# A change to a kernel

A Trainium2 kernel in raw Bass. Each change is traced through the code before it is run; then its result is given, and at the end why.

## The inputs

From the reference program:

~~~python
kernel_name = 'mk_perceiver_d1_seqx_r4_b5f8c8'
~~~

The reference program's inputs, by name, type and shape:

~~~text
x: float32 [64, 32, 256]
ctx_768: float32 [64, 257, 192]
L0_xattn_Wq: float32 [256, 256]
L0_xattn_bq: float32 [256]
L0_xattn_Wk: float32 [192, 256]
L0_xattn_bk: float32 [256]
L0_xattn_Wv: float32 [192, 256]
L0_xattn_bv: float32 [256]
L0_xattn_Wo: float32 [256, 256]
L0_xattn_bo: float32 [256]
L0_attn_W: float32 [256, 256]
L0_attn_proj: float32 [256]
L0_attn_concat_w: float32 [256, 512]
L0_attn_concat_b: float32 [256]
L0_ffn_Wg: float32 [8, 256]
L0_ffn_W1: float32 [8, 1024, 256]
L0_ffn_b1: float32 [8, 1024]
L0_ffn_Wo: float32 [256, 512]
L0_ffn_bo: float32 [256]
~~~

## The kernel

This version passes the check below. Parts that the changes do not touch are left out, as marked.

~~~python
from contextlib import ExitStack
import numpy as np
import concourse.bass as bass
from concourse import mybir
ALU = mybir.AluOpType
ACT = mybir.ActivationFunctionType
AX = mybir.AxisListType
F32 = mybir.dt.float32
F32R = mybir.dt.float32r
F16 = mybir.dt.float16
I32 = mybir.dt.int32
T, NQ, C, CK, NK = 64, 32, 256, 192, 257
NKP = 258
VH = 17
NT = T * NQ
NTILE = NT // 128
# ... lines 17 to 19 left out
E, HF = 8, 512
# ... lines 21 to 24 left out
C_ID = 0
# ... lines 26 to 31 left out
C_ONE = 498
# ... lines 33 to 35 left out
C_END = 659
# ... lines 37 to 59 left out
def head_order():
    j, half, hh, gl, dd = np.meshgrid(*(np.arange(n) for n in (2, 2, 2, 2, 16)), indexing="ij")
    return (half * 128 + (2 * j + gl) * 32 + hh * 16 + dd).reshape(-1)
def build(nc, d, out, vx_d, w1_d, y_d, g_d):
    ctx = ExitStack()
    with ctx:
        def sem(name):
            return ctx.enter_context(nc.semaphore(name))
# ... lines 68 to 73 left out
        def put(name, shape, dt=F32):
            size = 2 if dt == F16 else 4
            for n in shape[1:]:
                size *= n
            size = -(-size // 32) * 32
            at, end = top[0]
            assert at + size <= end, (name, at + size - end)
            top[0][0] += size
            return nc.alloc_sbuf_tensor_at(name, shape, dt, offset=at)
        area(0, 27)
        cst = put("cst", [128, C_END])
        xb = put("xb", [128, NTILE, C])
# ... lines 86 to 88 left out
        mv = put("mv", [128, NTILE, 2])
        rs = put("rs", [128, NTILE])
        epw = put("epw", [128, 2, NTILE])
        spare = put("spare", [128, 2, E])
        gl = put("gl", [128, NTILE, E])
        g8 = put("g8", [128, NTILE, E])
# ... lines 95 to 98 left out
        gs = put("gs", [128, 4, NTILE])
# ... lines 100 to 109 left out
        WgT = put("WgT", [128, 2, 32])
        ident = cst[:, C_ID:C_ID + 128]
# ... lines 112 to 220 left out
        with nc.Block() as block:
            @block.sync
            def _(sp):
# ... lines 224 to 228 left out
                sp.dma_start(cst[:, 0:C_MN], d["cst"][:, 0:C_MN]).then_inc(s_id, 16)
# ... lines 230 to 249 left out
                sp.dma_start(cst[:, C_MN:C_END], d["cst"][:, C_MN:C_END]).then_inc(s_c2, 16)
# ... lines 251 to 284 left out
                for j in range(3, NPAIR):
# ... lines 286 to 301 left out
                    if j == 3:
# ... lines 303 to 306 left out
                        sp.dma_start(WgT[:, :, :], d["WgT"].rearrange("(k p) n -> p k n", p=128)).then_inc(s_w2, 16)
# ... lines 308 to 318 left out
            def _(g):
# ... lines 320 to 324 left out
                def rstd(c):
# ... lines 326 to 329 left out
                    g.tensor_tensor(rs[:, k], mv[:, k, 1], epw[:, 0, k], ALU.add).then_inc(s_ep, 1)
                    g.wait_ge(s_ep, 3 + c)
                    g.tensor_tensor(rs[:, k], rs[:, k], epw[:, 1, k], ALU.pow).then_inc(s_rs, 1)
                    g.wait_ge(s_rs, c + 1)
                def wlow(n, h):
# ... lines 335 to 337 left out
                    g.tensor_tensor(lo[:, c], wA[:, n % 2, c], hi[:, c].bitcast(F32), ALU.subtract).then_inc(s_wsd, 1)
                    g.wait_ge(s_wsd, 2 * n + h + 1)
                rstd(0)
                def split(j, n):
# ... lines 342 to 354 left out
                    else:
                        g.wait_ge(s_lo, 2 * j + 1)
                        g.tensor_tensor(hA[64:128, b, 1, :, :], cx[64:128, b, 1, :, :],
                                        hA[64:128, b, 1, :, :].bitcast(F32), ALU.subtract).then_inc(s_lo, 1)
# ... lines 359 to 392 left out
                for i in range(T + 2):
# ... lines 394 to 408 left out
                    if i % 3 == 0 and 0 <= q < 2 * E:
                        g.wait_ge(w_h, q + 1)
                        g.tensor_tensor(whl[q % 2][:, 1, :], wst[q % 2][:, :], whl[q % 2][:, 0, :].bitcast(F32),
                                        ALU.subtract).then_inc(w_l, 1)
# ... lines 413 to 420 left out
                    if 49 <= i < 49 + NTILE:
                        m = i - 49
                        g.tensor_tensor(xb[:, m, :], xb[:, m, :], base[:, :], ALU.add).then_inc(s_xbb, 1)
                        g.wait_ge(s_xbb, m + 1)
            @block.vector
            def _(v):
                def stats(first, count):
                    for n in range(first, first + count):
                        v.bn_stats(st[:, n, :], xa[:, n, :]).then_inc(s_st, 1)
                    for n in range(first, first + count):
                        v.wait_ge(s_st, n + 1)
                        v.bn_aggr(mv[:, n, :], st[:, n, :]).then_inc(s_mv, 1)
# ... lines 433 to 436 left out
                def qevac(c):
                    for m in range(2):
                        v.wait_ge(s_q, 2 * c + m + 1)
                        v.tensor_scalar(qT[:, m, 512 * c:512 * c + 512], held("q", c, m)[:, :], bcol[:, m:m + 1], 0.25,
                                        ALU.add, ALU.mult).then_inc(s_qe, 1)
# ... lines 442 to 449 left out
                v.tensor_tensor(wL[:, :, :], wA[:, :, :], wH[:, :, :].bitcast(F32), ALU.subtract).then_inc(s_wl, 1)
# ... lines 451 to 457 left out
                def base_row():
                    v.wait_ge(s_c2, 16)
                    v.wait_ge(s_base, 1)
                    v.tensor_tensor(base[:, :], held("b")[:, 0:C], bcc[:, 0, :], ALU.add).then_inc(s_basee, 1)
# ... lines 462 to 478 left out
                def total(i):
# ... lines 480 to 483 left out
                    v.tensor_tensor(Os[:, i % 2, :, :].rearrange("p a b -> p (a b)"), pO[:, 0:4 * VH],
                                    tm[:, i % 2, :, :].rearrange("p a b -> p (a b)"), ALU.add).then_inc(s_oa, 1)
# ... lines 486 to 520 left out
            def _(a):
                def qchunk(c):
                    for k in range(2):
# ... lines 524 to 526 left out
                        a.activation(xnT[:, k, :], held("t", c, k)[:, :], ACT.Copy).then_inc(s_t0e, 1)
                def highs(j):
                    a.wait_ge(s_cx[j], 48)
                    for n in range(2):
                        a.activation(hA[:, j, n, :, :], cx[:, j, n, :, :], ACT.Copy).then_inc(s_hi, 1)
                a.wait_ge(s_fill, 1)
                a.activation(PT[:, 0, 1, 0, :], PT[:, 0, 0, 0, :], ACT.Copy).then_inc(s_fill, 1)
# ... lines 534 to 544 left out
                a.activation(wH[:, :, :], wA[:, :, :], ACT.Copy).then_inc(s_wh, 1)
# ... lines 546 to 571 left out
                for i in range(-1, T + 1):
# ... lines 573 to 588 left out
                    if i % 3 == 2 and 0 <= q < 2 * E:
# ... lines 590 to 592 left out
                        a.activation(whl[q % 2][:, 0, :], wst[q % 2][:, :], ACT.Copy).then_inc(w_h, 1)
                    if i in (9, 11, 29):
                        n = (9, 11, 29).index(i)
                        a.wait_ge([s_w2, s_w2, s_ws][n], [48, 48, 16][n])
                        a.activation(whalves(n)[0], wA[:, n % 2, :], ACT.Copy).then_inc(s_wsh, 1)
            @block.tensor
            def _(t):
# ... lines 600 to 605 left out
                def take(*key):
                    n = spot[key]
                    if n >= 3:
                        _, s, val = uses[n - 3]
                        t.wait_ge(s, val)
                    return B[4 + n % 3]
# ... lines 612 to 632 left out
                def kproj(i, m):
                    b = take("k", i, m)
# ... lines 635 to 638 left out
                def vproj(i):
                    b = take("v", i)
# ... lines 641 to 645 left out
                def scores(i):
# ... lines 647 to 650 left out
                    for g in range(4):
                        r = slice(32 * g, 32 * g + 32)
                        for m in range(2):
                            mm = t.matmul(B[g][64 * m:64 * m + 64, 0:NKP], QF[r, i % 2, m, :], kT[r, i % 2, m, :],
                                          start=True, stop=True, skip_group_check=True)
                        if g % 2:
                            mm.then_inc(s_s, 1)
                def transp(i, p):
                    b = take("p", i, p)
                    t.wait_ge(s_ex, 4 * i + 2 * p + 2)
                    for gg in range(2):
                        for c in range(2):
                            o = 256 * gg + 128 * c
                            mm = t.transpose(b[:, o:o + 128], Pm[:, i % 2, 2 * p + gg, 128 * c:128 * c + 128], ident)
                    mm.then_inc(s_t, 1)
                def weigh(i):
# ... lines 667 to 670 left out
                    for p in range(2):
                        t.wait_ge(s_pte[p], i + 1)
                        for gg in range(2):
                            g = 2 * p + gg
                            for c in range(2):
                                for h in range(4):
                                    r = slice(32 * h, 32 * h + 32)
                                    mm = t.matmul(pO[r, VH * g:VH * g + VH], PT[:, i % 2, p, 2 * gg + c, r],
                                                  Vs[:, i % 4, c, 4 * (h // 2) + g, h % 2, :], start=first,
                                                  stop=(c == 1), skip_group_check=True)
                                first = False
                    mm.then_inc(s_o, 1)
                def busy(n):
                    for _ in range(n):
                        t.matmul(B[0][:, :], cst[:, C_ONE:C_ONE + 128], cst[:, 0:512], start=True, stop=True,
                                 skip_group_check=True)
# ... lines 687 to 691 left out
                b = take("x")
# ... lines 693 to 697 left out
                def base_row():
                    t.wait_ge(s_c2, 16)
                    t.wait_ge(s_w3, 16 * 2)
                    b = take("b")
                    for k in range(2):
                        mm = t.matmul(b[:, 0:C], bcol[:, 4 + k:5 + k].broadcast_to([128, 128]), Wo[:, k, :],
# ... lines 704 to 738 left out
        yn = put("yn", [128, 4, C])
        gh = put("gh", [128, 2, 512])
        area(167, 187)
        hp = put("hp", [128, 2, 512])
        xn = put("xn", [128, 4, C])
# ... lines 744 to 749 left out
        nb = put("nb", [128, 2, NTILE])
# ... lines 751 to 760 left out
        ms = put("ms", [128, E])
        th = put("th", [128, E, 16])
        tb16 = put("tb16", [128, E, 16])
        tb0 = put("tb0", [128, 1])
        sel = put("sel", [128, 40])
# ... lines 766 to 772 stand in the diff
        bb = put("bb", [128, E, 1024])
        u_y = sem("u_y")
        u_x = sem("u_x")
        u_st = sem("u_st")
        u_mv = sem("u_mv")
        u_r = sem("u_r")
        u_rs = sem("u_rs")
        u_xn = sem("u_xn")
# ... lines 781 to 798 left out
        u_b2 = sem("u_b2")
        u_x3 = sem("u_x3")
# ... lines 801 to 808 left out
        f_st = sem("f_st")
        f_mv = sem("f_mv")
        f_r = sem("f_r")
        f_rs = sem("f_rs")
        f_yn = sem("f_yn")
# ... lines 814 to 827 stand in the diff
        w_b = sem("w_b")
        w_o = sem("w_o")
        m01 = cst[:, C_M01:C_M01 + 1]
        m10 = cst[:, C_M01 + 1:C_M01 + 2]
        uses = [(("y", c, h), u_x, 2 * c + h + 1) for c in range(2) for h in range(2)]
        for k in range(6):
# ... lines 834 to 850 left out
            if 0 <= k - 2 < 4:
                uses += [(("t3", k - 2, h), f_hi, 2 * (k - 2) + h + 1) for h in range(2)]
            if 0 <= c < 4:
                uses += [(("at", c), u_ate, c + 1)]
            if 0 <= k - 2 < 4:
                uses += [(("g", k - 2), f_gl, k - 1)]
# ... lines 857 to 866 stand in the diff
            if c == 0:
                t.wait_ge(u_i16, 3)
            t.wait_ge(u_mk, c + 1)
            t.wait_ge(u_cs, c + 1)
            t.matmul(b[:, 0:40].rearrange("p (n e) -> p n e", e=E), O16[:, :],
                     csum[:, c, 0:E].unsqueeze(1).broadcast_to([128, 5, E]), start=True, stop=False,
                     skip_group_check=True)
            for n in range(1, 5):
                t.matmul(b[:, E * n:40].rearrange("p (n e) -> p n e", e=E), O16[:, :], Mk[:, k:k + 5 - n, 0:E],
                         start=False, stop=False, skip_group_check=True)
            t.matmul(b[:, 0:32].rearrange("p (n e) -> p n e", e=E), U16[:, :], Mk[:, k:k + 4, 0:E],
                     start=False, stop=True, skip_group_check=True).then_inc(u_r2, 1)
        def slots(t, c):
            for k in range(2):
                t.wait_ge(u_ab, 2 * c + k + 1)
                for j in range(4 * k, 4 * k + 4):
                    mm = t.matmul(pI[:, 0:128], Bv[:, j, :], A16[:, j, :], start=(c == 0 and j == 0),
                                  stop=(c == 3 and j == 7), skip_group_check=True)
            mm.then_inc(u_iv, 1)
        def positions(v, link, c, b):
            k = slice(4 * c, 4 * c + 4)
            v.wait_ge(u_r2, c + 1)
            v.tensor_tensor(pr[:, :, :, :], oh[:, :, k, :],
                            b[:, 0:32].rearrange("p (n e) -> p n e", e=E).unsqueeze(1).broadcast_to([128, 2, 4, E]),
                            ALU.mult).then_inc(u_rk, 1)
            v.wait_ge(u_rk, c + 1)
            link(v.tensor_reduce(pf[:, :, k], pr[:, :, :, :], AX.X, ALU.add))
            link(v.tensor_copy(p8[:, :, :], pf[:, :, k]))
            link(v.tensor_scalar(rq[:, 0, :, :], p8[:, :, :], 127, None, ALU.bitwise_and))
            link(v.tensor_scalar(rq[:, 1, :, :], p8[:, :, :], 7, None, ALU.logical_shift_right))
            link(v.tensor_copy(rf[:, :, :, :], rq[:, :, :, :]))
            link(v.tensor_tensor(T16[:, :, :], i16[:, 0:16].unsqueeze(1).broadcast_to([128, 8, 16]),
                                 rf[:, 1, :, :].rearrange("p k j -> p (k j)").unsqueeze(2).broadcast_to([128, 8, 16]),
                                 ALU.is_equal))
        def marks(v, c):
            if c:
                v.wait_ge(u_iv, c)
            for k in range(2):
                v.tensor_tensor(Bv[:, 4 * k:4 * k + 4, :].rearrange("p j (e t) -> p j e t", t=16),
                                oht[:, k, :, :].unsqueeze(3).broadcast_to([128, 4, E, 16]),
                                T16[:, 4 * k:4 * k + 4, :].unsqueeze(2).broadcast_to([128, 4, E, 16]), ALU.mult)
                v.tensor_tensor(A16[:, 4 * k:4 * k + 4, :], i16[:, :].unsqueeze(1).broadcast_to([128, 4, 128]),
                                rf[:, 0, k, :].unsqueeze(2).broadcast_to([128, 4, 128]), ALU.is_equal).then_inc(u_ab, 1)
        with nc.Block() as block:
            @block.sync
            def _(sp):
                sp.wait_ge(s_ote, T)
                def load_expert(e):
# ... lines 915 to 922 stand in the diff
                    sp.wait_ge(w_s[p], 512)
                def load_bias(e):
                    sp.dma_start(bb[:, e, :], bcast(d["b1"][e], 128)).then_inc(w_b, 16)
                sp.dma_start(c2[:, :], d["c2"]).then_inc(u_c2, 16)
                for e in range(5):
# ... lines 928 to 930 left out
                sp.wait_ge(u_y, 8)
                load_expert(5)
                for c in range(3):
                    store_y(c)
                sp.wait_ge(u_o, 8)
# ... lines 936 to 942 stand in the diff
            def _(t):
                t.wait_ge(s_ote, T)
                t.wait_ge(s_w2, 48)
                t.wait_ge(s_wsd, 6)
                def take(*key):
                    n = place[key]
                    if n >= 7:
                        _, s, val = uses[n - 7]
                        t.wait_ge(s, val)
                    return B[n % 7]
                def attended(c):
                    for h in range(2):
                        b = take("y", c, h)
                        for jj in range(2):
                            j = 4 * c + 2 * h + jj
                            for m in range(2):
                                mm = t.matmul(b[:, C * jj:C * jj + C], OT[:, m, 128 * j:128 * j + 128], Wo[:, m, :],
                                              start=(m == 0), stop=(m == 1))
                        mm.then_inc(u_y, 1)
                def hidden(c):
                    t.wait_ge(u_tl, 2 * c + 2)
                    for m in range(2):
                        b = take("h", c, m)
                        e = 0
                        for h in range(2):
                            s = slice(128 * m, 128 * m + 128)
# ... lines 969 to 972 left out
                def turned(c):
                    for h in range(2):
                        b = take("t", c, h)
                        for j in range(4):
                            if c == 0 and j < 2:
                                t.wait_ge(u_xv, j + 1)
                            else:
                                t.wait_ge(u_xn, 4 * c + j - 1)
                            mm = t.transpose(b[:, 128 * j:128 * j + 128], xn[:, j, 128 * h:128 * h + 128], ident)
                        mm.then_inc(u_t, 1)
                def logits(c):
                    b = take("s", c)
                    for h in range(2):
                        t.wait_ge(u_he, 2 * c + h + 1)
                        for r in range(2):
                            mm = t.matmul(b[64 * r:64 * r + 64, 0:256].rearrange("p (j s) -> p j s", s=64),
                                          bcol[:, 6 + h:7 + h].broadcast_to([128, 64]),
                                          hp[:, h, :].rearrange("p (j r s) -> p j r s", r=2, s=64)[:, :, r, :],
                                          start=(h == 0), stop=(h == 1), skip_group_check=True)
                    mm.then_inc(u_sc, 1)
                def products(c):
                    for h in range(2):
                        b = take("Y", c, h)
                        e = 0
                        for jj in range(2):
                            s = slice(256 * h + 128 * jj, 256 * h + 128 * jj + 128)
                            for i in range(2):
                                for x, w in ((xTh, 0), (xTh, 1), (xTl, 0)):
                                    mm = t.matmul(b[:, C * jj:C * jj + C], x[:, c % 2, i, s], WcR[:, w, i, C:2 * C],
                                                  start=(e == 0), stop=(e == 11), skip_group_check=True)
                                    e += 1
                        mm.then_inc(u_yp, 1)
                def direct(c):
                    for h in range(2):
                        b = take("ay", c, h)
                        e = 0
                        for jj in range(2):
                            s = slice(256 * h + 128 * jj, 256 * h + 128 * jj + 128)
                            for i in range(2):
                                for x, w in ((xTh, 0), (xTh, 1), (xTl, 0)):
                                    t.matmul(b[:, C * jj:C * jj + C], x[:, c % 2, i, s], WcR[:, w, i, 0:C],
                                             start=(e == 0), stop=False, skip_group_check=True)
                                    e += 1
                def crossed(c):
                    b = take("at", c)
                    t.wait_ge(u_a, 2 * c + 2)
                    for j in range(4):
                        mm = t.transpose(b[:, 128 * j:128 * j + 128], Ab[:, j, :], ident)
                    mm.then_inc(u_at, 1)
                def mixed(c):
                    t.wait_ge(u_ate, c + 1)
                    t.wait_ge(u_yb, 2 * c + 2)
                    for h in range(2):
                        b = bank("ay", c, h)
                        for jj in range(2):
                            j = 2 * h + jj
                            mm = t.matmul(b[:, C * jj:C * jj + C], AT[:, j, :], Yv[:, j, :],
# ... lines 1030 to 1060 stand in the diff
                                 skip_group_check=True)
                attended(0)
                attended(1)
                for k in range(6):
                    c = k - 1
# ... lines 1066 to 1077 left out
                    if 0 <= k - 3 < 2:
                        rank(t, k - 3, take("r", k - 3))
                    if 0 <= c < 4:
                        direct(c)
                    if k == 5:
                        take("idle")
                        t.wait_ge(u_z, 8)
                        busy(2)
                        t.wait_ge(f_mv, 16)
                        busy(1)
                        rank(t, 2, take("r", 2))
                    if 0 <= k - 2 < 4:
                        lifted(k - 2)
                    if 0 <= c < 4:
                        crossed(c)
                    if 0 <= k - 2 < 4:
# ... lines 1094 to 1101 stand in the diff
                cnt = [0]
                def link(ins):
                    cnt[0] += 1
                    ins.then_inc(u_ch, 1)
                    v.wait_ge(u_ch, cnt[0])
                def bc(ap):
                    return ap.unsqueeze(2).broadcast_to([128, 4, E])
                def first(c):
                    for h in range(2):
                        v.wait_ge(u_y, 2 * c + h + 1)
                        j = 4 * c + 2 * h
                        v.tensor_tensor(xb[:, j:j + 2, :], bank("y", c, h)[:, :].rearrange("p (a c) -> p a c", a=2),
                                        xb[:, j:j + 2, :], ALU.add).then_inc(u_x, 1)
                    for j in range(4):
                        v.wait_ge(u_x, 2 * c + j // 2 + 1)
                        v.bn_stats(st[:, 4 * c + j, :], xb[:, 4 * c + j, :]).then_inc(u_st, 1)
                    for j in range(4 * c, 4 * c + 4):
                        v.wait_ge(u_st, j + 1)
                        v.bn_aggr(mv[:, j, :], st[:, j, :]).then_inc(u_mv, 1)
                def lowered(c):
                    if c >= 2:
                        v.wait_ge(u_o, 2 * (c - 1))
                    for h in range(2):
                        v.wait_ge(u_te, 2 * c + h + 1)
                        v.tensor_tensor(xTl[:, c % 2, h, :], bank("t", c, h)[:, :], xTh[:, c % 2, h, :].bitcast(F32),
                                        ALU.subtract).then_inc(u_tl, 1)
                def normed():
                    v.wait_ge(u_r, 2)
# ... lines 1130 to 1154 stand in the diff
                        if c:
                            v.wait_ge(u_o, 2 * c)
                        v.tensor_tensor(Yv[:, 2 * h:2 * h + 2, :], bank("Y", c, h)[:, :].rearrange("p (a c) -> p a c", a=2),
                                        bcc[:, 1, :].unsqueeze(1).broadcast_to([128, 2, C]), ALU.add).then_inc(u_yb, 1)
                def masked(c):
# ... lines 1160 to 1162 left out
                    v.tensor_tensor(L[:, :, :], bank("s", c)[:, 0:256].rearrange("p (j s) -> p j s", s=64),
                                    cst[:, C_MN:C_MN + 64].unsqueeze(1).broadcast_to([128, 4, 64]), ALU.add
# ... lines 1165 to 1167 left out
                def weighted(c):
                    v.wait_ge(u_ex, 4 * c + 4)
                    link(v.reciprocal(sm[:, 2, :], sm[:, 1, :]))
                    v.wait_ge(u_az, 1)
                    if c:
                        v.wait_ge(u_at, c)
                    for h in range(2):
                        r = slice(64 * h, 64 * h + 64)
# ... lines 1176 to 1182 stand in the diff
                        v.scalar_tensor_tensor(out=xb[:, j:j + 2, :],
                                               in0=zs[:, h, :].rearrange("p (a c) -> p a c", a=2), scalar=m01,
                                               in1=xb[:, j:j + 2, :], op0=ALU.mult, op1=ALU.add).then_inc(u_x3, 1)
                    for j in range(4 * c, 4 * c + 4):
                        v.wait_ge(u_x3, j // 2 + 1)
                        v.bn_stats(st[:, j, :], xb[:, j, :]).then_inc(f_st, 1)
                    for j in range(4 * c, 4 * c + 4):
                        v.wait_ge(f_st, j + 1)
# ... lines 1191 to 1199 stand in the diff
                    for j in range(4 * c, 4 * c + 4):
                        v.wait_ge(f_gt, 8 * c + j - 4 * c + 1)
                        v.max_index(gi[:, j, :], g8[:, j, :], gl[:, j, :]).then_inc(f_gt, 1)
                def chosen(c):
                    k = slice(4 * c, 4 * c + 4)
                    v.wait_ge(f_gt, 8 * c + 8)
                    link(v.tensor_copy(gs[:, 0:2, k], gi[:, k, 0:2].rearrange("p n a -> p a n")))
                    iot = cst[:, C_IOTA:C_IOTA + 8].unsqueeze(1).broadcast_to([128, 4, E])
                    v.tensor_tensor(oh[:, 0, k, :], iot, bc(gs[:, 0, k]), ALU.is_equal)
                    link(v.tensor_tensor(oh[:, 1, k, :], iot, bc(gs[:, 1, k]), ALU.is_equal))
                    v.tensor_tensor(Mk[:, k, 0:E], oh[:, 0, k, :], oh[:, 1, k, :], ALU.add).then_inc(u_mk, 1)
                    v.wait_ge(u_mk, c + 1)
                    v.tensor_tensor(oht[:, :, :, :], oh[:, :, k, :],
                                    cst[:, C_TOK + 4 * c:C_TOK + 4 * c + 4].unsqueeze(1).unsqueeze(3)
                                    .broadcast_to([128, 2, 4, E]), ALU.mult)
                    if c < 3:
                        link(v.tensor_reduce(ms[:, :], Mk[:, k, 0:E].rearrange("p n e -> p e n"), AX.X, ALU.add))
                        v.tensor_tensor(csum[:, c + 1, 0:E], csum[:, c, 0:E], ms[:, :], ALU.add).then_inc(u_cs, 1)
                v.wait_ge(s_ote, T)
                v.wait_ge(s_w2, 48)
                v.wait_ge(s_xbb, NTILE)
                v.memset(csum[:, 0, :], 0.0).then_inc(u_cs, 1)
                v.tensor_copy(i16[:, :], cst[:, C_I128:C_I128 + 128]).then_inc(u_i16, 1)
                v.tensor_copy(U16[:, :], cst[:, C_U:C_U + 128]).then_inc(u_i16, 1)
                v.tensor_copy(O16[:, :], cst[:, C_ONE:C_ONE + 128]).then_inc(u_i16, 1)
# ... lines 1225 to 1227 left out
                first(1)
                for k in range(6):
                    if 0 <= k - 2 < 4:
                        third(k - 2)
                    if k < 4:
# ... lines 1233 to 1245 stand in the diff
                    if 0 <= k - 3:
# ... lines 1247 to 1254 stand in the diff
                        best(k - 2)
                        chosen(k - 2)
            @block.gpsimd
            def _(g):
                g.wait_ge(s_ote, T)
                g.memset(Ab[:, :, :], 0.0).then_inc(u_az, 1)
                def scales(n, c, moments, step, done):
                    k = slice(4 * c, 4 * c + 4)
                    g.wait_ge(moments, 4 * c + 4)
                    g.tensor_tensor(rs[:, k], mv[:, k, 1], epw[:, 0, k], ALU.add).then_inc(step, 1)
                    g.wait_ge(step, 3 * c + 1)
                    g.tensor_tensor(rs[:, k], rs[:, k], epw[:, 1, k], ALU.pow).then_inc(step, 1)
# ... lines 1267 to 1279 stand in the diff
                def normed(c):
# ... lines 1281 to 1287 stand in the diff
                                     scale=rs[:, n:n + 1]).then_inc(u_xn, 1)
# ... lines 1289 to 1300 stand in the diff
                        if c:
                            a.wait_ge(u_sc, c)
                        a.activation(hp[:, m, :], bank("h", c, m)[:, :], ACT.Tanh).then_inc(u_he, 1)
                def highs(c):
                    if c >= 2:
                        a.wait_ge(u_o, 2 * (c - 1))
                    for h in range(2):
                        a.wait_ge(u_t, 2 * c + h + 1)
                        a.activation(xTh[:, c % 2, h, :], bank("t", c, h)[:, :], ACT.Copy).then_inc(u_te, 1)
                def exps(c):
# ... lines 1311 to 1313 left out
                    for j in range(4):
                        a.activation(L[:, j, :], L[:, j, :], ACT.Exp, bias=sm[:, 0, j:j + 1],
                                     accum_out=sm[:, 1, j:j + 1]).then_inc(u_ex, 1)
                def weights(c):
                    a.wait_ge(u_at, c + 1)
                    if c:
# ... lines 1320 to 1330 stand in the diff
                        if c:
# ... lines 1332 to 1338 stand in the diff
                        a.activation(gh[:, h, :], bank("t3", c, h)[:, :], ACT.Copy).then_inc(f_hi, 1)
                normed(0)
                for k in range(6):
                    if 0 <= k - 1 < 4:
                        squashed(k - 1)
                    if k < 4:
# ... lines 1345 to 1352 stand in the diff
                        gate_in(k - 2)
# ... lines 1354 to 1362 stand in the diff
        xl = put("xl", [128, 2, 2, 128], F32R)
        WoT = put("WoT", [128, 4, C])
        area(199, 207.75)
        sg = put("sg", [128, 2, 512])
        gg = put("gg", [128, 2, 512])
# ... lines 1368 to 1373 left out
        pi = put("pi", [128, 2, NTILE], I32)
# ... lines 1375 to 1382 left out
        fo = put("fo", [128, NTILE, C])
# ... lines 1384 to 1410 left out
        with nc.Block() as block:
            @block.sync
            def _(sp):
# ... lines 1414 to 1418 left out
                for j in range(NTILE):
# ... lines 1420 to 1424 left out
            def _(g):
                g.wait_ge(r_iv, 1)
                g.wait_ge(f_yd, 64)
# ... lines 1428 to 1437 left out
                for j in range(NTILE):
# ... lines 1439 to 1446 left out
            def glu(v, i):
# ... lines 1448 to 1454 left out
                v.tensor_tensor(sg[:, i % 2, :], ab(i)[1][:, :], bf[:, bass.DynSlice(w + 512, 512)], ALU.add
# ... lines 1456 to 1459 left out
                v.tensor_tensor(gg[:, i % 2, :], ab(i)[0][:, :], bf[:, bass.DynSlice(w, 512)], ALU.add
# ... lines 1461 to 1463 left out
                v.tensor_tensor(gg[:, i % 2, :], gg[:, i % 2, :], sg[:, i % 2, :], ALU.mult).then_inc(e_g, 1)
            def final(v, j):
                v.wait_ge(c_o, j + 1)
                v.tensor_tensor(fo[:, j, :], B[4 + j % 4][:, 0:C], xb[:, j, :], ALU.add).then_inc(c_f, 1)
            @block.vector
            def _(v):
                cnt = [0]
                def link(ins):
# ... lines 1472 to 1480 stand in the diff
                link(v.tensor_tensor(th[:, :, :], B[0][:, 32:40].unsqueeze(2).broadcast_to([128, E, 16]),
                                     cst[:, C_TH:C_TH + 16].unsqueeze(1).broadcast_to([128, E, 16]), ALU.is_gt))
                link(v.tensor_tensor(tb16[:, :, :], th[:, :, :], c2[:, 0:E].unsqueeze(2).broadcast_to([128, E, 16]),
                                     ALU.mult))
                link(v.tensor_reduce(tb0[:, :], tb16[:, :, :].rearrange("p e m -> p (e m)"), AX.X, ALU.add))
# ... lines 1486 to 1488 left out
                link(v.tensor_reduce(tj[:, 0, :], th[:, :, :], AX.X, ALU.add))
                v.wait_ge(r_i, 1)
                v.tensor_copy(inv[:, :], B[1][:, 0:40]).then_inc(r_iv, 1)
                link(v.tensor_tensor(lt[:, :, :], c2[:, 48:112].rearrange("p (a b) -> p a b", b=E),
                                     tj[:, 0, :].unsqueeze(1).broadcast_to([128, E, E]), ALU.mult))
                link(v.tensor_reduce(tj[:, 1, :], lt[:, :, :], AX.X, ALU.add))
                link(v.tensor_tensor(te[:, :, :], cst[:, C_I128:C_I128 + 40].unsqueeze(2).broadcast_to([128, 40, E]),
                                     tj[:, 1, :].unsqueeze(1).broadcast_to([128, 40, E]), ALU.is_ge))
                link(v.tensor_reduce(tf[:, :], te[:, :, :], AX.X, ALU.add))
                link(v.tensor_scalar(tf[:, :], tf[:, :], float(E - 1), None, ALU.min))
                v.tensor_scalar(ew[:, 0, :], tf[0:1, :], 4096.0, None, ALU.mult).then_inc(r_sel, 1)
                v.tensor_scalar(ew[:, 1, :], tf[0:1, :], 1024.0, None, ALU.mult).then_inc(r_sel, 1)
                link(v.tensor_tensor(tj[:, 2, :], tj[:, 1, :], tj[:, 0, :], ALU.subtract))
                link(v.tensor_scalar(tj[:, 2, :], tj[:, 2, :], 128.0, None, ALU.mult))
                v.wait_ge(f_ge, 2)
                link(v.tensor_reduce(gs[:, 2, :], gl[:, :, :], AX.X, ALU.add))
                link(v.reciprocal(gs[:, 0, :], gs[:, 2, :]))
                link(v.tensor_tensor(gs[:, 1, :], gs[:, 1, :], gs[:, 0, :], ALU.mult))
                link(v.tensor_tensor(gs[:, 2, :], gs[:, 0, :], gs[:, 1, :], ALU.add))
                link(v.tensor_scalar(gs[:, 2, :], gs[:, 2, :], 1e-9, None, ALU.add))
                link(v.reciprocal(gs[:, 3, :], gs[:, 2, :]))
                link(v.tensor_tensor(cmb[:, :, :], gs[:, 0:2, :],
                                     gs[:, 3, :].unsqueeze(1).broadcast_to([128, 2, NTILE]), ALU.mult))
                link(v.tensor_tensor(gs[:, 0, :], cmb[:, 0, :], cmb[:, 1, :], ALU.add))
                def rows():
                    link(v.tensor_tensor(oh[:, :, :, :].rearrange("p k n e -> p (k n) e"),
                                         oh[:, :, :, :].rearrange("p k n e -> p (k n) e"),
                                         tj[:, 2, :].unsqueeze(1).broadcast_to([128, 2 * NTILE, E]), ALU.mult))
                    link(v.tensor_reduce(gs[:, 2:4, :].rearrange("p k n -> p (k n)"),
                                         oh[:, :, :, :].rearrange("p k n e -> p (k n) e"), AX.X, ALU.add))
                    link(v.tensor_tensor(pf[:, :, :], pf[:, :, :], gs[:, 2:4, :], ALU.add))
                    v.tensor_copy(pi[:, :, :], pf[:, :, :]).then_inc(r_pi, 1)
                v.wait_ge(r_sel, 4)
                for i in range(NS):
                    v.wait_ge(e_hi, i + 1)
                    v.tensor_tensor(xl[:, i % 2, :, :].rearrange("p k n -> p (k n)"), tb(i)[:, 0:C],
                                    xh[:, i % 2, :, :].rearrange("p k n -> p (k n)").bitcast(F32), ALU.subtract
# ... lines 1526 to 1530 left out
                    if i >= 2 and i - 2 < NTILE:
                        n = i - 2
                        v.scalar_tensor_tensor(out=xb[:, n, :], in0=bcc[:, 2, :], scalar=gs[:, 0, n:n + 1],
                                               in1=xb[:, n, :], op0=ALU.mult, op1=ALU.add).then_inc(r_b3, 1)
                glu(v, NS - 1)
                v.wait_ge(r_b3, NTILE)
                for j in range(NTILE):
# ... lines 1538 to 1540 left out
                    v.tensor_scalar(zc[:, j % 2, :], cg[:, j % 4, 0, :], cmb[:, 0, j:j + 1], None, ALU.mult
# ... lines 1542 to 1544 left out
                    v.scalar_tensor_tensor(out=zc[:, j % 2, :], in0=cg[:, j % 4, 1, :], scalar=cmb[:, 1, j:j + 1],
                                           in1=zc[:, j % 2, :], op0=ALU.mult, op1=ALU.add).then_inc(c_z, 1)
                    if j >= 2:
                        final(v, j - 2)
                final(v, NTILE - 2)
                final(v, NTILE - 1)
            @block.scalar
            def _(a):
                def high(i):
# ... lines 1554 to 1556 left out
                    a.activation(xh[:, i % 2, :, :].rearrange("p k n -> p (k n)"), tb(i)[:, 0:C], ACT.Copy
                                 ).then_inc(e_hi, 1)
                a.wait_ge(f_gs, 2)
                a.activation(gs[:, 1, :], gs[:, 1, :], ACT.Exp).then_inc(f_ge, 1)
                a.activation(gl[:, :, :], gl[:, :, :], ACT.Exp).then_inc(f_ge, 1)
# ... lines 1562 to 1567 left out
                for j in range(NTILE):
# ... lines 1569 to 1571 left out
                    a.activation(zT[:, j % 2, :], B[j % 2][:, :], ACT.Copy).then_inc(c_te, 1)
            @block.tensor
            def _(t):
                rank(t, 3, B[0])
                def busy(n, width=512):
                    for _ in range(n):
                        t.matmul(B[6][:, 0:width], cst[:, C_ONE:C_ONE + 128], cst[:, 0:width], start=True, stop=True,
                                 skip_group_check=True)
# ... lines 1580 to 1588 left out
                def turn(i):
# ... lines 1590 to 1592 left out
                    for k in range(2):
                        mm = t.transpose(tb(i)[:, 128 * k:128 * k + 128], Xg[:, i % 3, 128 * k:128 * k + 128], ident)
# ... lines 1595 to 1621 left out
                for _ in range(12):
                    t.matmul(B[2][:, :], cst[:, C_ONE:C_ONE + 128], cst[:, 0:512], start=True, stop=True,
                             skip_group_check=True)
# ... lines 1625 to 1684 left out
~~~

## The check

Each version is built for the chip and then run in the instruction-level simulator with its race detector on. The run must end, and the outputs must be finite and agree with the reference within bounds. A version can fail by a data race, a semaphore race, a deadlock, NaN or inf, wrong values, a read of memory that it has not written, or a refusal by the build. The simulator fills memory that was never written with NaN and refuses most reads of bytes that still belong to an earlier tile. The race detector takes semaphore waits and drains, with what follows from them, as order. Queue order serves between TensorE's matmuls and transposes, except in the row-tile case below; on another engine it does not order a compute instruction's write after an earlier compute instruction's read, whatever the distance. It also counts as data races, when nothing orders them, two engines on one PSUM bank and 32-partition quadrant, reads included; two matmuls from different row tiles of one tiling mode into one bank and quadrant; and two Pool instructions in which different Q7 cores both read or both write the same 16 partitions, the cores being counted from each operand's start partition. A wait on an engine's compute instruction covers its earlier compute instructions. Most reads of SBUF or PSUM bytes last written under another tensor's name are refused, padding included.

## Change 1, to the kernel above

~~~diff
--- before.py
+++ after.py
@@ -766,7 +766,10 @@
         iT = put("iT", [128, 128])
         U16 = put("U16", [128, 128], F16)
         O16 = put("O16", [128, 128], F16)
-        gc = put("gc", [128, 128])
+        s8 = put("s8", [128, E])
+        um = put("um", [128, 4, E])
+        ka = put("ka", [128, NTILE])
+        kb = put("kb", [128, NTILE])
         area(26.8125, 27)
         pf = put("pf", [128, 2, NTILE])
         area(167, 199)
@@ -814,14 +817,13 @@
         f_yd = sem("f_yd")
         f_t = sem("f_t")
         f_hi = sem("f_hi")
-        f_g = sem("f_g")
         f_gm = sem("f_gm")
-        f_gc = sem("f_gc")
         f_gl = sem("f_gl")
         f_gs = sem("f_gs")
         f_ge = sem("f_ge")
-        f_yv = sem("f_yv")
-        f_hv = sem("f_hv")
+        f_s8 = sem("f_s8")
+        f_um = sem("f_um")
+        u_k = sem("u_k")
         u_xv = sem("u_xv")
         f_gt = sem("f_gt")
         w_r = sem("w_r")
@@ -857,10 +859,6 @@
         place = {u[0]: n for n, u in enumerate(uses)}
         def bank(*key):
             return B[place[key] % 7]
-        def by_vector(c):
-            return 3 if c == 3 else 2
-        def on_scalar(c):
-            return 4 * c + 2
         pI = B[7]
         def rank(t, c, b):
             k = 4 * c
@@ -915,8 +913,7 @@
                     sp.dma_start(W1[:, 4096 * e:4096 * e + 4096].bitcast(F32), w1_d[e].rearrange("p a k n -> p (a k n)")
                                  ).then_inc(w_r, 16)
                 def store_y(c):
-                    sp.wait_ge(f_yn, min(2 * c + 2, 7))
-                    sp.wait_ge(f_yv, 2 * c + by_vector(c))
+                    sp.wait_ge(f_yn, 4 * c + 4)
                     sp.dma_start(y_d.rearrange("(n p) c -> p n c", p=128)[:, 4 * c:4 * c + 4, :], yn[:, :, :]
                                  ).then_inc(f_yd, 16)
                 for p in range(2):
@@ -936,7 +933,6 @@
                 load_expert(6)
                 load_expert(7)
                 store_y(3)
-                sp.wait_ge(u_b2, 4)
                 for e in range(5):
                     load_bias(e)
             @block.tensor
@@ -1030,31 +1026,30 @@
                                           start=False, stop=(jj == 1), skip_group_check=True)
                         mm.then_inc(u_o, 1)
                 def lifted(c):
-                    for h in range(2):
-                        b = take("t3", c, h)
-                        for j in range(4):
-                            if j < by_vector(c):
-                                t.wait_ge(f_yv, 2 * c + j + 1)
-                            else:
-                                t.wait_ge(f_yn, 2 * c + j + 1 - by_vector(c))
-                            mm = t.transpose(b[:, 128 * j:128 * j + 128], yn[:, j, 128 * h:128 * h + 128], ident)
+                    for p in range(2):
+                        b = take("t3", c, p)
+                        t.wait_ge(u_x3, 2 * c + p + 1)
+                        for h in range(2):
+                            for jj in range(2):
+                                o = 256 * h + 128 * jj
+                                mm = t.transpose(b[:, o:o + 128], xb[:, 4 * c + 2 * p + jj, 128 * h:128 * h + 128],
+                                                 ident)
                         mm.then_inc(f_t, 1)
                 def gated(c):
                     b = take("g", c)
-                    for h in range(2):
-                        if c < 3:
-                            t.wait_ge(f_hi, 2 * c + h + 1)
-                        elif h == 0:
-                            t.wait_ge(f_hi, 7)
-                        else:
-                            t.wait_ge(f_hv, 1)
-                        for j in range(4):
-                            mm = t.matmul(b[32 * j:32 * j + 32, 0:128], WgT[:, h, :], gh[:, h, 128 * j:128 * j + 128],
-                                          start=(h == 0), stop=(h == 1), skip_group_check=True)
+                    if c == 0:
+                        for h in range(2):
+                            t.matmul(b[:, 64:64 + E], cst[:, C_ONE:C_ONE + 128], WgT[:, h, 0:E],
+                                     start=(h == 0), stop=(h == 1), skip_group_check=True)
+                    for p in range(2):
+                        t.wait_ge(f_hi, 2 * c + p + 1)
+                        for jj in range(2):
+                            o = E * (2 * p + jj)
+                            for h in range(2):
+                                x = 256 * h + 128 * jj
+                                mm = t.matmul(b[:, o:o + E], gh[:, p, x:x + 128], WgT[:, h, 0:E],
+                                              start=(h == 0), stop=(h == 1), skip_group_check=True)
                     mm.then_inc(f_gm, 1)
-                def turned_back(c):
-                    t.wait_ge(f_gc, c + 1)
-                    t.transpose(bank("g", c)[:, 128:256], gc[:, :], ident).then_inc(f_g, 1)
                 def busy(n):
                     for _ in range(n):
                         t.matmul(bank("idle")[:, :], cst[:, C_ONE:C_ONE + 128], cst[:, 0:512], start=True, stop=True,
@@ -1094,8 +1089,6 @@
                         gated(k - 2)
                     if 0 <= c < 4:
                         mixed(c)
-                    if 0 <= k - 2 < 4:
-                        turned_back(k - 2)
                 slots(t, 2)
             @block.vector
             def _(v):
@@ -1130,25 +1123,6 @@
                     for j in range(2):
                         v.tensor_scalar(xn[:, j, :], xb[:, j, :], mv[:, j, 0:1], rs[:, j:j + 1],
                                         ALU.subtract, ALU.mult).then_inc(u_xv, 1)
-                def final_norm(c):
-                    if c:
-                        v.wait_ge(f_t, 2 * c)
-                        v.wait_ge(f_yd, 16 * c)
-                    v.wait_ge(f_r, 3 * c + 2)
-                    for j in range(by_vector(c)):
-                        n = 4 * c + j
-                        v.tensor_scalar(yn[:, j, :], xb[:, n, :], mv[:, n, 0:1], rs[:, n:n + 1],
-                                        ALU.subtract, ALU.mult).then_inc(f_yv, 1)
-                def gate_in():
-                    v.wait_ge(f_t, 8)
-                    v.wait_ge(f_gm, 3)
-                    v.tensor_copy(gh[:, 1, :], bank("t3", 3, 1)[:, :]).then_inc(f_hv, 1)
-                def kept(c):
-                    if c == 0:
-                        v.wait_ge(u_xv, 2)
-                    v.wait_ge(u_xn, on_scalar(c))
-                    v.scalar_tensor_tensor(out=xb[:, 4 * c:4 * c + 4, :], in0=xn[:, :, :], scalar=m10,
-                                           in1=xb[:, 4 * c:4 * c + 4, :], op0=ALU.mult, op1=ALU.add).then_inc(u_b2, 1)
                 def values(c):
                     for h in range(2):
                         v.wait_ge(u_yp, 2 * c + h + 1)
@@ -1176,7 +1150,7 @@
                         v.tensor_tensor(Ab[r, :, 64 * h:64 * h + 64], L[r, :, :],
                                         sm[r, 2, :].unsqueeze(2).broadcast_to([64, 4, 64]), ALU.mult).then_inc(u_a, 1)
                 def third(c):
-                    v.wait_ge(u_b2, c + 1)
+                    v.wait_ge(u_b2, 4 * c + 4)
                     for h in range(2):
                         v.wait_ge(u_z, 2 * c + h + 1)
                         j = 4 * c + 2 * h
@@ -1191,9 +1165,17 @@
                         v.bn_aggr(mv[:, j, :], st[:, j, :]).then_inc(f_mv, 1)
                 def best(c):
                     k = slice(4 * c, 4 * c + 4)
-                    v.wait_ge(f_g, c + 1)
-                    v.tensor_copy(gl[:, k, :], bank("g", c)[:, 128:256].rearrange("p (n e) -> p n e", e=32)[:, :, 0:E]
-                                  ).then_inc(f_gl, 1)
+                    if c == 0:
+                        v.wait_ge(f_gm, 1)
+                        v.tensor_copy(s8[:, :], bank("g", 0)[:, 64:64 + E]).then_inc(f_s8, 1)
+                        v.wait_ge(f_s8, 1)
+                    v.wait_ge(f_mv, 4 * c + 4)
+                    v.tensor_tensor(um[:, :, :], bc(mv[:, k, 0]), s8[:, :].unsqueeze(1).broadcast_to([128, 4, E]),
+                                    ALU.mult).then_inc(f_um, 1)
+                    v.wait_ge(f_um, c + 1)
+                    v.wait_ge(f_gm, c + 1)
+                    v.tensor_tensor(gl[:, k, :], bank("g", c)[:, 0:4 * E].rearrange("p (n e) -> p n e", e=E),
+                                    um[:, :, :], ALU.subtract).then_inc(f_gl, 1)
                     v.wait_ge(f_gl, c + 1)
                     for j in range(4 * c, 4 * c + 4):
                         v.max(g8[:, j, :], gl[:, j, :]).then_inc(f_gt, 1)
@@ -1233,13 +1215,9 @@
                         lowered(k)
                     if 0 <= k - 1 < 4:
                         masked(k - 1)
-                    if k < 4:
-                        kept(k)
                     if k == 5:
                         best(2)
                         chosen(2)
-                    if 0 <= k - 2 < 4:
-                        final_norm(k - 2)
                     if 0 <= k - 1 < 4:
                         weighted(k - 1)
                         values(k - 1)
@@ -1247,8 +1225,6 @@
                         positions(v, link, k - 3, bank("r", k - 3))
                     if k + 2 < 4:
                         first(k + 2)
-                    if k == 5:
-                        gate_in()
                     if 0 <= k - 3:
                         marks(v, k - 3)
                     if 0 <= k - 2 < 4 and k != 4:
@@ -1267,13 +1243,22 @@
                     g.tensor_scalar(nb[:, n, k], mv[:, k, 0], -1.0, 1.0, ALU.mult, ALU.mult).then_inc(step, 1)
                     g.wait_ge(step, 3 * c + 3)
                     g.tensor_tensor(nb[:, n, k], nb[:, n, k], rs[:, k], ALU.mult).then_inc(done, 1)
+                def keep(c):
+                    k = slice(4 * c, 4 * c + 4)
+                    g.wait_ge(u_rs, c + 1)
+                    g.tensor_scalar(ka[:, k], rs[:, k], m10, 1.0, ALU.mult, ALU.add).then_inc(u_k, 1)
+                    g.tensor_scalar(kb[:, k], nb[:, 0, k], m10, 1.0, ALU.mult, ALU.mult).then_inc(u_k, 1)
+                    g.wait_ge(u_k, 2 * c + 2)
                 scales(0, 0, u_mv, u_r, u_rs)
+                keep(0)
                 scales(0, 1, u_mv, u_r, u_rs)
+                keep(1)
                 for k in range(6):
                     if 0 <= k - 2 < 4:
                         scales(1, k - 2, f_mv, f_r, f_rs)
                     if k + 2 < 4:
                         scales(0, k + 2, u_mv, u_r, u_rs)
+                        keep(k + 2)
             @block.scalar
             def _(a):
                 a.wait_ge(s_ote, T)
@@ -1281,7 +1266,6 @@
                     a.wait_ge(u_rs, c + 1)
                     if c:
                         a.wait_ge(u_t, 2 * c)
-                        a.wait_ge(u_b2, c)
                     for j in range(2 * (c == 0), 4):
                         n = 4 * c + j
                         a.activation(xn[:, j, :], xb[:, n, :], ACT.Identity, bias=nb[:, 0, n:n + 1],
@@ -1289,12 +1273,19 @@
                 def final_norm(c):
                     a.wait_ge(f_rs, c + 1)
                     if c:
-                        a.wait_ge(f_t, 2 * c)
                         a.wait_ge(f_yd, 16 * c)
-                    for j in range(by_vector(c), 4):
+                    for j in range(4):
                         n = 4 * c + j
                         a.activation(yn[:, j, :], xb[:, n, :], ACT.Identity, bias=nb[:, 1, n:n + 1],
                                      scale=rs[:, n:n + 1]).then_inc(f_yn, 1)
+                def kept(c):
+                    a.wait_ge(u_k, 2 * c + 2)
+                    if c == 0:
+                        a.wait_ge(u_xv, 2)
+                    a.wait_ge(u_xn, 4 * c + 2)
+                    for n in range(4 * c, 4 * c + 4):
+                        a.activation(xb[:, n, :], xb[:, n, :], ACT.Identity, bias=kb[:, n:n + 1], scale=ka[:, n:n + 1]
+                                     ).then_inc(u_b2, 1)
                 def squashed(c):
                     for m in range(2):
                         a.wait_ge(u_h, 2 * c + m + 1)
@@ -1320,11 +1311,6 @@
                         a.wait_ge(u_o, 2 * c)
                     a.activation(AT[:, :, :].rearrange("p j n -> p (j n)"), bank("at", c)[:, :], ACT.Copy
                                  ).then_inc(u_ate, 1)
-                def gate_out(c):
-                    a.wait_ge(f_gm, c + 1)
-                    if c:
-                        a.wait_ge(f_g, c)
-                    a.activation(gc[:, :], bank("g", c)[:, 0:128], ACT.Copy).then_inc(f_gc, 1)
                 def outs(c):
                     for h in range(2):
                         a.wait_ge(u_o, 2 * c + h + 1)
@@ -1332,7 +1318,7 @@
                             a.wait_ge(u_x3, 2 * (c - 1) + h + 1)
                         a.activation(zs[:, h, :], bank("ay", c, h)[:, :], ACT.Tanh).then_inc(u_z, 1)
                 def gate_in(c):
-                    for h in range(2 - (c == 3)):
+                    for h in range(2):
                         a.wait_ge(f_t, 2 * c + h + 1)
                         if c:
                             a.wait_ge(f_gm, c)
@@ -1345,8 +1331,6 @@
                         highs(k)
                     if 0 <= k - 1 < 4:
                         exps(k - 1)
-                    if 0 <= k - 2 < 4:
-                        final_norm(k - 2)
                     if k + 1 < 4:
                         normed(k + 1)
                     if 0 <= k - 2 < 4:
@@ -1354,9 +1338,11 @@
                     if 0 <= k - 1 < 4:
                         weights(k - 1)
                     if 0 <= k - 2 < 4:
-                        gate_out(k - 2)
+                        final_norm(k - 2)
                     if 0 <= k - 1 < 4:
                         outs(k - 1)
+                    if k < 4:
+                        kept(k)
         area(155, 167)
         Xg = put("Xg", [128, 3, C])
         xh = put("xh", [128, 2, 2, 128], F32R)
@@ -1472,9 +1458,12 @@
                     cnt[0] += 1
                     ins.then_inc(r_c, 1)
                     v.wait_ge(r_c, cnt[0])
-                v.tensor_tensor(gs[:, 1, :], g8[:, :, 1], g8[:, :, 0], ALU.subtract).then_inc(f_gs, 1)
-                v.tensor_tensor(gl[:, :, :], gl[:, :, :], g8[:, :, 0].unsqueeze(2).broadcast_to([128, NTILE, E]),
-                                ALU.subtract).then_inc(f_gs, 1)
+                link(v.tensor_tensor(gs[:, 1, :], g8[:, :, 1], g8[:, :, 0], ALU.subtract))
+                v.tensor_tensor(gs[:, 1, :], gs[:, 1, :], rs[:, :], ALU.mult).then_inc(f_gs, 1)
+                link(v.tensor_tensor(gl[:, :, :], gl[:, :, :], g8[:, :, 0].unsqueeze(2).broadcast_to([128, NTILE, E]),
+                                     ALU.subtract))
+                v.tensor_tensor(gl[:, :, :], gl[:, :, :], rs[:, :].unsqueeze(2).broadcast_to([128, NTILE, E]),
+                                ALU.mult).then_inc(f_gs, 1)
                 positions(v, link, 3, B[0])
                 marks(v, 3)
                 v.wait_ge(u_c2, 16)
~~~

### Trace

1. Hunks in order.
- `gc` (512 B) is replaced by `s8`, `um`, `ka`, `kb`.
- Semaphores `f_g`, `f_gc`, `f_yv`, `f_hv` go; `f_s8`, `f_um`, `u_k` come.
- `by_vector` and `on_scalar` go.
- `store_y` waits on `f_yn` only, and SP loses `u_b2` before `load_bias`.
- `lifted` transposes `xb`; `gated` swaps operands and adds a column sum at 64:72; `turned_back` goes.
- Vector loses `final_norm`, `gate_in`, `kept`; `third` waits `u_b2` 4c+4; `best` subtracts mean times `s8`.
- Pool gains `keep`. Scalar gains `kept` and all of `final_norm`, and loses `gate_out`.
- The last block multiplies `gs[:,1]` and `gl` by `rs`.

2. Space: 32+128+64+64 = 288 B, below the 512 B of `gc`. `ka` and `kb` are written by Pool after `u_rs`, `s8` and `um` by Vector, each before its reader. Any older owner of these bytes would be in left-out lines. Pool reaches `keep(0)` only after `s_ote` and, through `u_mv`, after Vector's work on tile group 0.

3. Algebra of `kept`. The old form was xb + m10*xn, with xn = xb*rs + nb. The new scale is `rs*m10+1` and the bias `nb*m10`, which is equal. ACTIVATE computes func(scale*in+bias) with [128,1] pointers, as the Trainium skill's ScalarE page states, so the operands are legal. Pool's `m10` is a pointer scalar in SBUF.

4. Does `kept` overwrite `xb` before its readers finish? Vector's statistics precede `u_mv`, hence `u_rs` and `u_k`. Vector's two `xn` writes are covered by `u_xv` 2. `u_xn` after group c is 2, 6, 10, 14, which is 4c+2. For c=0 and c=3 the waits are exact. `third(c)` needs 4, 8, 12, 16 on `u_b2`, and `kept` gives four per group. Closed by `a.wait_ge(u_xn, 4 * c + 2)`.

5. Can `normed(c)` overwrite `xn` without the old `u_b2` wait? The old reader is gone. Remaining readers are the transposes, covered by `a.wait_ge(u_t, 2 * c)`; those transposes also waited on `u_xv`.

6. `bb` starts at 167 KiB and five experts take 20 KiB, covering `hp` and `xn`. Does SP need the removed wait? SP has passed `u_o` 8. `mixed(3)` follows the transposes of `xn` and the reads of `hp` on TensorE, which in turn waited for their writers. Nothing else reads `xn` now. Closed.

7. `rs`, `nb` and `mv` inside block 2. `scales(1,c)` rewrites `rs[:,k]` after `f_mv` 4c+4. Vector reached that after `u_b2` 4c+4, which is behind `normed(c)` and `kept(c)` on Scalar, and `keep` ended with its own `u_k` wait. The rewrite of `mv` by `bn_aggr` is behind Pool's reads through `u_k`, and behind Vector's own `normed` through `u_xv` and `u_b2`. Closed.

8. `lifted(c)`, p=0, waits `u_x3` 2c+1 and reads tiles 4c and 4c+1, which the first `third` instruction wrote; p=1 waits one more. The layout 256h+128jj matches `x` in `gated`. `f_t` counts two per group, and `f_hi` now reaches 8, as `uses` lists. `gh` is rewritten only after `f_gm` c.

9. PSUM in `gated`. Each output column group runs start then add before the next start. A later start clears the bank's bits, not data, so the finished sums at 64:72 and at lower columns survive, as the Trainium skill's PSUM page states. Output is 128 partitions by 8 columns. Ones times `WgT` gives each expert's column sum on all rows. (x·W − mean·sum W) times `rs` is the old logit. `rs` is positive, so the top two and their order hold except for rounding near ties.

10. `best`: `mv[:,k,0]` expands to [128,4,8], as does `s8`. For c=0 `f_s8` is waited. `um` is waited as `f_um` 1, 2, 3, 4, and the prior read of `um` is closed by `f_gl` c. `best(2)` and `best(3)` both run at k=5 with counts 3 and 4. Bank "g" is released by `f_gl`, after the `s8` copy too.

11. Deadlock? Scalar k=0: `kept(0)` needs `keep(0)`, issued before Pool's loop. k=2: `gate_in(0)` needs `lifted(0)`, which needs `third(0)`, fed by `outs(0)` and `kept(0)`, both issued by Scalar at k≤1. `weights(1)` needs `crossed(1)`, issued by TensorE before `gated(0)`. `final_norm(1)` needs `f_yd` 16, from `store_y(0)` on `f_yn` 4. `final_norm(3)` needs 48; `store_y(2)` precedes SP's `u_o` 8 wait. k=5: `rank(2)` needs `chosen(2)`, which needs `gated(2)` from k=4. No cycle.

12. The new read of `rs` in the last block: who orders columns 12:16? The writer is Pool's pow in `scales(1,3)`, counted on `f_r` 11 and followed by `f_rs` 4. Vector formerly waited `f_r` 3c+2; that is gone. `best(3)` waits `f_gm` 4, which follows `gate_in(3)`; Scalar had then passed only `f_rs` 3, because `final_norm(3)` comes after. So no printed semaphore carries this edge. It rests on the end of `nc.Block()`: if engines drain and meet there, the read is ordered; otherwise it is a data race. The start of block 2 waits `s_ote`, `s_wsd`, `s_xbb` explicitly, which hints at caution but does not show the absence of a join. The printed lines do not settle this. In time, Pool's short operations start at `f_mv` 16, while Vector still has `best(3)` and `chosen(3)`, so the value would be right anyway.

13. The same block: `link` separates each subtract from its multiply, and `f_gs` reaches 2 for Scalar's Exp. `yn` is guarded by `f_yd` 64 on Pool where `xh` and `xl` reuse its bytes. `xb` is rewritten by Vector only after `e_hi`, behind Scalar's `final_norm(3)`.

14. Weighing: counts, banks and algebra close everywhere within block 2. The riskiest access is Vector's read of `rs` across the block boundary, closed only by the join at the exit of the second `with nc.Block() as block:`. If that join does not count, the fault is a data race; near-tie routing is a minor second risk. A pass is the likelier forecast.

Verdict before the run: it passes the check (chance of passing: 62 in 100).

### Result

The version passed the check.

## Why change 1 passed

A near version failed with a data race:

~~~text
PsumBankConflict: PSUM bank conflict (core 0): DVE READ(bank4) and the earlier PE WRITE(bank4) both use PSUM bank 4, partitions 0-31, and nothing orders them: the earlier instruction is PE instruction #4629 and engine DVE is only synchronized with PE instructions through #4621.
Prior Instruction I-10319 :  PE Matmult out=[dt.float32@bank4_set+24:[[512, 128], [1, 8]]] in=[dt.float32@WgT_71_set+32:[[64, 128], [1, 8]], dt.float32@gh_9971_set+896:[[1024, 128], [1, 128]]] start_tensor_calc=False stop_tensor_calc=True tile_size=(128, 128) tile_position=(0, 0)  update:S[f_gm]++1
[cut]
~~~

From that version to this one:

~~~diff
--- before.py
+++ after.py
@@ -1040,7 +1040,6 @@
                     if c == 0:
                         for h in range(2):
-                            mm = t.matmul(b[:, 64:64 + E], cst[:, C_ONE:C_ONE + 128], WgT[:, h, 0:E],
-                                          start=(h == 0), stop=(h == 1), skip_group_check=True)
-                        mm.then_inc(f_s8, 1)
+                            t.matmul(b[:, 64:64 + E], cst[:, C_ONE:C_ONE + 128], WgT[:, h, 0:E],
+                                     start=(h == 0), stop=(h == 1), skip_group_check=True)
                     for p in range(2):
                         t.wait_ge(f_hi, 2 * c + p + 1)
@@ -1168,7 +1167,7 @@
                     k = slice(4 * c, 4 * c + 4)
                     if c == 0:
+                        v.wait_ge(f_gm, 1)
+                        v.tensor_copy(s8[:, :], bank("g", 0)[:, 64:64 + E]).then_inc(f_s8, 1)
                         v.wait_ge(f_s8, 1)
-                        v.tensor_copy(s8[:, :], bank("g", 0)[:, 64:64 + E]).then_inc(f_s8, 1)
-                        v.wait_ge(f_s8, 2)
                     v.wait_ge(f_mv, 4 * c + 4)
                     v.tensor_tensor(um[:, :, :], bc(mv[:, k, 0]), s8[:, :].unsqueeze(1).broadcast_to([128, 4, E]),
~~~

The easiest place to break is the new copy of the gate column sums out of bank "g" in `best(0)`. `gated(0)` writes them to columns 64:72, then writes the logits to columns 0:32 of the same bank with eight more matmuls. Disjoint columns do not help: the check's rule, matched by the Trainium skill's PSUM page, counts two engines on one bank and 32-partition quadrant, so Vector must wait for the last of the eight.

The passing kernel has `v.wait_ge(f_gm, 1)` before `v.tensor_copy(s8[:, :], ...)`, and `f_gm` rises on the last logit matmul through `mm.then_inc(f_gm, 1)`.

The near version put `mm.then_inc(f_s8, 1)` on the ones matmul and let Vector copy after `v.wait_ge(f_s8, 1)`. Its message says DVE is synchronized with PE through #4621, likely that ones matmul, and names PE #4629, eight later. I-10319 writes bank 4 at +24, reads `gh` at +896 (p=1, h=1, jj=1: 512 + 256 + 128) and updates `f_gm`, so it is the last matmul of `gated(0)`. The other Vector read of bank "g" in `best(0)` stands behind `v.wait_ge(f_gm, c + 1)`, so the DVE read is the `s8` copy.

Elsewhere, `kept` rewrites `xb` in place behind `u_k` and `a.wait_ge(u_xn, 4 * c + 2)`, and `third` waits for 4c+4 on `u_b2`.

On a chip. No chip run of this version is shown, and a pass in the simulator leaves that open.

The trace in hindsight. The forecast was right. Steps 4, 7, 8 and 10 carried it with waits that recount correctly, but the deciding wait was passed over: step 10 says "For c=0 `f_s8` is waited" and never cites `v.wait_ge(f_gm, 1)` before the copy. Step 9 treats the bank's written bits, not a Vector read beside TensorE writes. Step 12's doubt over `rs` columns 12:16 is settled as to the check: the race detector found the read ordered. Whether the block's end or a left-out wait does it is not printed. Its timing remark is a guess, and step 2 rests on left-out lines for any older owner of the bytes.

To carry over. When a second result is packed into a PSUM bank that TensorE goes on filling without waiting for the other engine's read, check that this read waits for the last matmul into that bank and quadrant, not for the one that finishes its own columns.
